# A change to a kernel

A Trainium2 kernel in raw Bass. Each change is traced through the code before it is run; then its result is given, and at the end why.

## The inputs

From the reference program:

~~~python
kernel_name = 'mk_dlrm_tower_d1_rec_r8_b34b01'
~~~

The reference program's inputs, by name, type and shape:

~~~text
r_dense_t: float32 [2048, 256]
ids: int32 [2048, 26]
tbl_0: float32 [1000, 64]
tbl_1: float32 [1000, 64]
tbl_2: float32 [1000, 64]
tbl_3: float32 [125000, 64]
tbl_4: float32 [12500, 64]
tbl_5: float32 [12500, 64]
tbl_6: float32 [12500, 64]
tbl_7: float32 [1000, 64]
tbl_8: float32 [12500, 64]
tbl_9: float32 [12500, 64]
tbl_10: float32 [1000, 64]
tbl_11: float32 [125000, 64]
tbl_12: float32 [125000, 64]
tbl_13: float32 [12500, 64]
tbl_14: float32 [12500, 64]
tbl_15: float32 [1000, 64]
tbl_16: float32 [1250, 64]
tbl_17: float32 [12500, 64]
tbl_18: float32 [1000, 64]
tbl_19: float32 [1000, 64]
tbl_20: float32 [1250, 64]
tbl_21: float32 [1000, 64]
tbl_22: float32 [1000, 64]
tbl_23: float32 [1250, 64]
tbl_24: float32 [1000, 64]
tbl_25: float32 [1250, 64]
W_top1: float32 [768, 512]
b_top1: float32 [512]
W_top2: float32 [512, 256]
b_top2: float32 [256]
W_top3: float32 [256, 1]
L0_rec_Wd: float32 [128, 256]
L0_rec_gd: float32 [128]
L0_rec_bd: float32 [128]
L0_rec_Ws: float32 [128, 64]
L0_rec_gs: float32 [128]
L0_rec_bs: float32 [128]
L0_rec_Wsi: float32 [32, 26]
L0_rec_gsi: float32 [32]
L0_rec_bsi: float32 [32]
L0_rec_Wl: float32 [512, 528]
L0_rec_gl: float32 [512]
L0_rec_bl: float32 [512]
~~~

## The kernel

This version passes the check below. Parts that the changes do not touch are left out, as marked.

~~~python
from contextlib import ExitStack
import numpy as np
import concourse.bass as bass
from concourse import mybir
F32 = mybir.dt.float32
F32R = mybir.dt.float32r
I32 = mybir.dt.int32
ALU = mybir.AluOpType
ACT = mybir.ActivationFunctionType
AX = mybir.AxisListType.X
EPS = 1e-5
VOCAB = [1000, 1000, 1000, 125000, 12500, 12500, 12500, 1000, 12500, 12500, 1000, 125000, 125000,
         12500, 12500, 1000, 1250, 12500, 1000, 1000, 1250, 1000, 1000, 1250, 1000, 1250]
B = 2048
NF = len(VOCAB)
D = 64
E = 128
NP = 32
DD = 256
ML = 512
USED = 384
H1, H2 = 512, 256
SQ = 4
GU = 8
SU = SQ * GU
UB = 4
SB = UB * SU
GB = UB * GU
NB = B // SB
NT = 13
PAIRS = (4, 3, 3, 3)
FIRST = (0, 4, 7, 10)
GN = 2 * NT
NG = NB * GN
HALF = SB // 2
SPAN = 6
UH = SU // 2
UNDER_WAY = 4
SLOTS = NP + 2
KC = 5
NK = 18
ZROW = NP * SLOTS
PACK = 384
ZPAD = 3 + NP * (SLOTS + 1)
COL_SUM, COL_ONE, COL_ONES = 31, 63, 96
def pair_at(p, k):
    row, slot = divmod(p * SLOTS + 2 + p + k, SLOTS)
    if row >= NP or slot < 2 or slot - 2 == row:
        return None
    return max(row, slot - 2), min(row, slot - 2)
def interaction_rows():
    at = [pair_at(p, k + 1) for k in range(NK) for p in range(NP)]
    taken, rows = set(), []
    for pair in at:
        if pair is None or pair in taken:
# ... lines 56 to 64 left out
def landings(j, one, batches):
    return 16 * len(range(one, 2 * PAIRS[j], UNDER_WAY)) * batches
def samples_of(t):
    return 128 * t // NF, (128 * t + 127) // NF
def parts_of_u(j):
    lo, hi = UH * j, UH * j + UH - 1
    parts = []
    for t in range(NT):
        first, last = samples_of(t)
        if first <= hi and last >= lo:
            parts.append((t, max(first, lo), min(last, hi)))
    assert parts[-1][0] < FIRST[j] + PAIRS[j]
    return parts
def dlrm_kernel(nc, a):
    scratch = nc.dram_tensor("products", (NB, 128, GB, SLOTS), F32, kind="Internal").ap()
    with ExitStack() as ctx:
        def sb(name, shape, dt=F32):
            return ctx.enter_context(nc.sbuf_tensor(name, shape, dt))
        def pb(name):
            return ctx.enter_context(nc.psum_tensor(name, [128, 512], F32))
        def sem(name):
            return ctx.enter_context(nc.semaphore(name))
# ... lines 87 to 97 left out
        bias_w = sb("bias_w", [128, E], F32R)
# ... lines 99 to 104 left out
        wy_high = sb("wy_high", [128, E], F32R)
# ... lines 106 to 120 left out
        b1z = sb("b1z", [128, 4])
        w2 = sb("w2", [128, 4, H2])
        b2 = sb("b2", [128, 2])
# ... lines 124 to 126 left out
        wk_high = sb("wk_high", [128, KC, ML], F32R)
        wk_low = sb("wk_low", [128, KC, ML], F32R)
# ... lines 129 to 133 left out
        rows = sb("rows", [128, UB, GU, D])
# ... lines 135 to 141 left out
        ut_high = sb("ut_high", [128, UH * NP], F32R)
        ut_low = sb("ut_low", [128, UH * NP], F32R)
        y_sq = sb("y_sq", [E, SU, NP])
        y_sum = sb("y_sum", [E, SU])
        y_sd = sb("y_sd", [E, SU])
        y_rs = sb("y_rs", [E, SU])
        feat = sb("feat", [E, UB, SU, SLOTS])
# ... lines 149 to 161 left out
        zt_high = sb("zt_high", [128, KC, 128], F32R)
        zt_low = sb("zt_low", [128, KC, 128], F32R)
# ... lines 164 to 169 left out
        h1 = sb("h1", [128, 4, 128])
        h2 = sb("h2", [128, 2, 128])
        y_row = sb("y_row", [1, NB, SB])
        eps_col = sb("eps_col", [128, 1])
        p_t, p_q, p_u, p_z, p_a, p_b = (pb(n) for n in ("p_t", "p_q", "p_u", "p_z", "p_a", "p_b"))
        p_y = ctx.enter_context(nc.psum_tensor("p_y", [128, 1024], F32))
        skew = zb[:, 3:3 + NP * (SLOTS + 1)].rearrange("b (p k) -> b p k", k=SLOTS + 1)
        plain = zb[:, 0:ZROW].rearrange("b (p c) -> b p c", c=SLOTS)
# ... lines 178 to 213 left out
        et_ready = sem("et_ready")
        q_done = sem("q_done")
        q_used = sem("q_used")
# ... lines 217 to 221 left out
        u_done = sem("u_done")
        ut_high_ready = sem("ut_high_ready")
        ut_low_ready = sem("ut_low_ready")
        y_done = sem("y_done")
        sq_ready = sem("sq_ready")
# ... lines 227 to 229 left out
        y_ready = sem("y_ready")
        z_done = sem("z_done")
        zs_ready = sem("zs_ready")
        z_stored = [sem(f"z_stored{m}") for m in range(2)]
# ... lines 234 to 243 left out
        zb_in = [sem(f"zb_in{quarter}") for quarter in range(UB)]
# ... lines 245 to 249 left out
        zt_low_ready = sem("zt_low_ready")
        pack_done = sem("pack_done")
        pack_ready = sem("pack_ready")
        l_done = sem("l_done")
# ... lines 254 to 258 left out
        hz_done = sem("hz_done")
        hz_ready = sem("hz_ready")
        h1_done = sem("h1_done")
        h1_half_done = sem("h1_half_done")
        h1_ready = sem("h1_ready")
        h2_done = sem("h2_done")
        h2_ready = sem("h2_ready")
        out_done = sem("out_done")
        out_ready = sem("out_ready")
        out_stored = sem("out_stored")
        def after(eng, semaphore, count):
            if not isinstance(count, int) or count > 0:
                eng.wait_ge(semaphore, count)
        def stages(n):
            return n < NB, 1 <= n <= NB, 2 <= n
        def iterations(eng, body, peel=False):
            body(0, 0)
            body(1, 1)
            with eng.Fori(2, NB - 1 if peel else NB) as i:
                body(i, 2)
            if peel:
                body(NB - 1, NB - 1)
            body(NB, NB)
            body(NB + 1, NB + 1)
        def present(n, j):
            units, layer, _ = stages(n)
            return units, (layer if j < 1 else units), (layer if j < 2 else units)
        FOLD = ((0, 1, 2), (3, 4))
        assert [c for chunks in FOLD for c in chunks] == list(range(KC))
        N_FIRST, N_X, N_TOP = 5, 3, 5
        block = ctx.enter_context(nc.Block())
        @block.sync
        def _(sp):
# ... lines 292 to 302 left out
            dense = a["dense"].rearrange("(n b) d -> n b d", b=SB)
            def load_dense(i):
                sp.dma_start(dense_x[:], dense[i]).then_inc(dense_x_in, 16)
            def read_quarter(of, quarter):
                sp.sem_inc(read_begun, 1)
                for s in range(SQ):
                    at = 32 * s + GU * quarter
                    sp.dma_start(plain[at:at + GU],
                                 scratch[of, 32 * s:32 * s + 32, GU * quarter:GU * quarter + GU, :].rearrange("p g c -> g p c")
                                 ).then_inc(zb_in[quarter], 16)
            def body(i, n):
                units, layer, top = stages(n)
                for j in range(UB):
# ... lines 316 to 320 left out
                    if present(n, j)[2]:
                        of, quarter = (i - 1 if j < 2 else i), (j - 2) % UB
                        sp.wait_ge(zs_ready, UB * i + j - 1)
                        sp.dma_start(scratch[of, :, GU * quarter:GU * quarter + GU, :],
                                     zs[:, j % 2]).then_inc(z_stored[j % 2], 16)
                        if j < 2:
                            sp.wait_ge(z_stored[j % 2], 32 * i)
                            read_quarter(of, quarter)
                        if j == 3:
                            if layer:
                                sp.wait_ge(zc_ready, 2 * i)
                                sp.sem_inc(read_begun, 1)
                            for m in range(2):
                                sp.wait_ge(z_stored[m], 32 * i + 16)
                                read_quarter(of, m)
            load_dense(0)
# ... lines 337 to 346 left out
            def load_top():
                sp.dma_start(b1[:], a["b1"]).then_inc(top_weights_in, 16)
                sp.dma_start(w1[:, 3:5, :], a["W1"][ML:ML + DD, :].rearrange("(c p) m -> p c m", p=128)
                             ).then_inc(top_weights_in, 16)
                sp.dma_start(w2[:], a["W2"].rearrange("(c p) m -> p c m", p=128)).then_inc(top_weights_in, 16)
                sp.dma_start(b2[:], a["b2"]).then_inc(top_weights_in, 16)
                sp.dma_start(w3[:], a["W3"]).then_inc(top_weights_in, 16)
# ... lines 354 to 359 left out
        def _(pool):
            for n in range(NB):
                for j in range(UB):
                    k = UB * n + j
                    if k < 2:
                        pool.wait_ge(index_ready, k + 1)
                    elif k == UB:
                        pool.wait_ge(index_ready, 3)
                    after(pool, rows_ready, k - UB + 1)
                    for g in range(2 * PAIRS[j]):
                        if g >= UNDER_WAY:
                            pool.wait_ge(gathered[j][g % UNDER_WAY], landings(j, g % UNDER_WAY, n) + 16 * (g // UNDER_WAY))
                        t = FIRST[j] + g // 2
                        pool.indirect_dma_start(
                            out=rows[:, j, g, :], out_offset=None, in_=a["table"],
                            in_offset=bass.IndirectOffsetOnAxis(ap=index[:, n, t, g % 2:g % 2 + 1], axis=0),
                        ).then_inc(gathered[j][g % UNDER_WAY], 16)
        @block.tensor
        def _(pe):
            def hidden_1(n, m, chunks, out, start=True, stop=True):
                for c in chunks:
                    last = nc.tensor.matmul(out, w1[:, c, 128 * m:128 * m + 128],
                                            hz[:, c, :] if c < 3 else dt_all[:, n - 2, c - 3, :],
                                            start=start and c == chunks[0], stop=stop and c == chunks[-1])
                return last
            def turn_z_hat(i):
                pe.wait_ge(z_hat_ready, i - 1)
                for c in range(3):
                    last = nc.tensor.transpose(p_b[:, 128 * c:128 * c + 128], z_hat[:, 128 * c:128 * c + 128], eye[:])
                last.then_inc(hz_done, 1)
            def layer_matmuls(i, n):
                pe.wait_ge(zt_ready, i)
                pe.wait_ge(zt_low_ready, 2 * i - 1)
                if n == 1:
                    pe.wait_ge(top_ready, 1)
                for c in range(KC):
                    nc.tensor.matmul(p_b[:], zt_high[:, c, :], wk_low[:, c, :], start=c == 0, stop=False)
                for c in range(KC):
                    nc.tensor.matmul(p_b[:], zt_high[:, c, :], wk_high[:, c, :], start=False, stop=False)
                pe.wait_ge(zt_low_ready, 2 * i)
                for c in range(KC):
                    last = nc.tensor.matmul(p_b[:], zt_low[:, c, :], wk_high[:, c, :], start=False, stop=c == KC - 1)
                last.then_inc(l_done, 1)
            pe.wait_ge(first_in, 16 * N_FIRST)
            nc.tensor.matmul(p_b[:, 0:D], centre[:], ws[:], start=True, stop=True).then_inc(wc_done, 1)
            pe.wait_ge(eye_in, 16)
            pe.wait_ge(wc_ready, 2)
# ... lines 407 to 416 left out
            def body(i, n):
                units, layer, top = stages(n)
                for j in range(UB):
# ... lines 420 to 465 left out
                    if j == 3 and top and n < NB:
                        pe.wait_ge(h2_ready, 2 * (i - 1))
                        for c in range(2):
                            last = nc.tensor.matmul(p_b[0:1, 256:384], w3[:, c:c + 1], h2[:, c, :],
                                                    start=c == 0, stop=c == 1)
                        last.then_inc(out_done, 1)
                    if lag1:
                        after(pe, y_ready, k - 1)
                        for h in range(2):
                            nc.tensor.matmul(p_y[:, 512 * h:512 * h + 512], bias_w[D * h:D * h + D, :],
                                             bias_c[D * h:D * h + D].rearrange("r s c -> r (s c)"),
                                             start=True, stop=False)
                        pe.wait_ge(ut_high_ready, k)
                        for w in (wy_low, wy_high):
                            for h in range(2):
                                nc.tensor.matmul(p_y[:, 512 * h:512 * h + 512], w[D * h:D * h + D, :],
                                                 ut_high[D * h:D * h + D, :], start=False, stop=False)
                        pe.wait_ge(ut_low_ready, k)
                        for h in range(2):
                            last = nc.tensor.matmul(p_y[:, 512 * h:512 * h + 512], wy_high[D * h:D * h + D, :],
                                                    ut_low[D * h:D * h + D, :], start=False, stop=True)
                        last.then_inc(y_done, 1)
                    if j == 3 and layer:
                        if n == 1:
# ... lines 490 to 502 left out
                        for c in range(2):
                            last = nc.tensor.matmul(p_a[:, 0:E], dt[:, c, :], wd[:, c, :], start=c == 0, stop=c == 1)
                        last.then_inc(x_done, 1)
                    if lag2:
                        pe.wait_ge(y_ready, k - 1)
                        pe.wait_ge(xt_ready, i if j < 2 else i + 1)
                        after(pe, zs_ready, k - 2)
                        for g in range(GU):
# ... lines 511 to 540 left out
                    if j == 2 and top and n < NB:
                        pe.wait_ge(h1_ready, 4 * (i - 1))
                        for m in range(2):
                            for c in range(4):
                                last = nc.tensor.matmul(p_b[:, 128 * m:128 * m + 128],
                                                        w2[:, c, 128 * m:128 * m + 128], h1[:, c, :],
                                                        start=c == 0, stop=c == 3)
                        last.then_inc(h2_done, 1)
                    if j == 0 and n == NB:
                        layer_matmuls(NB - 1, NB - 1)
                    if j == 1 and n == NB:
                        turn_z_hat(NB)
                        pe.wait_ge(dt_ready, 2 * NB)
# ... lines 554 to 565 left out
                    if j == 3 and n == NB:
                        pe.wait_ge(h2_ready, 2 * (NB - 1))
                        for c in range(2):
                            last = nc.tensor.matmul(p_u[0:1, 256:384], w3[:, c:c + 1], h2[:, c, :], start=c == 0, stop=c == 1)
                        last.then_inc(out_done, 1)
                    if j == 3 and layer and n != NB - 1:
                        layer_matmuls(i, n)
                    if j == 0 and n == NB + 1:
                        for m in range(4):
                            hidden_1(NB + 1, m, (3, 4), p_y[:, 512 * (m // 2) + 128 * (m % 2):512 * (m // 2) + 128 * (m % 2) + 128],
                                     start=m % 2 == 0, stop=False)
                        turn_z_hat(NB + 1)
                        pe.wait_ge(hz_ready, NB)
                        for m in range(4):
                            last = hidden_1(NB + 1, m, (0, 1, 2),
                                            p_y[:, 512 * (m // 2) + 128 * (m % 2):512 * (m // 2) + 128 * (m % 2) + 128],
                                            start=False, stop=m % 2 == 1)
                            if m % 2 == 1:
                                last.then_inc(h1_half_done, 1)
                    if j == 2 and n == NB + 1:
                        pe.wait_ge(h1_ready, 4 * NB)
                        for m in range(2):
                            for c in range(4):
                                last = nc.tensor.matmul(p_q[:, 128 * m:128 * m + 128],
                                                        w2[:, c, 128 * m:128 * m + 128], h1[:, c, :],
                                                        start=c == 0, stop=c == 3)
                        last.then_inc(h2_done, 1)
                    if j == 3 and n == NB + 1:
                        pe.wait_ge(h2_ready, 2 * NB)
                        for c in range(2):
                            last = nc.tensor.matmul(p_u[0:1, 256:384], w3[:, c:c + 1], h2[:, c, :], start=c == 0, stop=c == 1)
                        last.then_inc(out_done, 1)
            iterations(pe, body, peel=True)
        @block.scalar
        def _(act):
            def relu_1(m, of):
                nc.scalar.activation(h1[:, m, :], of, ACT.Relu, bias=b1z[:, m:m + 1]).then_inc(h1_ready, 1)
            def relu_2(m, of):
                nc.scalar.activation(h2[:, m, :], of[:, 128 * m:128 * m + 128], ACT.Relu, bias=b2[:, m:m + 1]).then_inc(h2_ready, 1)
            def put_out(i, of):
                nc.scalar.copy(y_row[:, i - 2, :], of[0:1, 256:384]).then_inc(out_ready, 1)
# ... lines 607 to 609 left out
            def body(i, n):
                units, layer, top = stages(n)
                for j in range(UB):
# ... lines 613 to 624 left out
                    if j == 0 and top and n < NB:
                        act.wait_ge(l_var_ready, i - 1)
                        nc.scalar.activation(l_sd[:], l_mv[:, 1:2], ACT.Sqrt, bias=eps_col[:]).then_inc(l_sd_ready, 1)
                    if lag1:
                        act.wait_ge(u_done, k)
                        after(act, y_done, k - 1)
                        nc.scalar.copy(ut_high[:], p_u[:]).then_inc(ut_high_ready, 1)
                    if j == 3 and layer:
                        for quarter in range(UB):
                            act.wait_ge(zb_in[quarter], 64 * i)
                        act.wait_ge(sum_put, i)
                        after(act, pack_done, i - 1)
                        nc.scalar.copy(zc[:, 0:NK * NP].rearrange("b (k p) -> b k p", p=NP), diagonals[:, 0:NK, :]
                                       ).then_inc(zc_ready, 1)
                        nc.scalar.copy(zc[:, NK * NP:].rearrange("b (k p) -> b k p", p=NP), slot_first[:, 0:2, :]
                                       ).then_inc(zc_ready, 1)
                    if j == 3 and n == NB:
                        act.wait_ge(h2_done, NB - 1)
                        after(act, out_done, NB - 2)
                        relu_2(0, p_y[:, 512:])
                        relu_2(1, p_y[:, 512:])
                    if j == 0 and units:
                        act.wait_ge(dt_put, i + 1)
                        after(act, x_done, i)
                        nc.scalar.copy(dt[:].rearrange("d c b -> d (c b)"), p_a[:, 0:DD]).then_inc(dt_ready, 1)
                        nc.scalar.copy(dt_all[:, i].rearrange("d c b -> d (c b)"), p_a[:, 0:DD]).then_inc(dt_ready, 1)
                    if j == 0 and top and n < NB:
                        act.wait_ge(hz_done, i - 1)
# ... lines 653 to 670 left out
                    if j == 3 and layer:
                        act.wait_ge(zt_done, i)
                        after(act, l_done, i - 1)
                        nc.scalar.copy(zt_high[:, 0:4, :].rearrange("r c b -> r (c b)"), p_a[:]).then_inc(zt_ready, 1)
                    if lag1:
                        act.wait_ge(y_done, k)
                        after(act, y_summed, k - 1)
                        nc.scalar.activation(y_sq[:].rearrange("e b p -> e (b p)"), p_y[:], ACT.Square).then_inc(sq_ready, 1)
                    if lag2:
                        act.wait_ge(z_done, k - 1)
                        after(act, z_stored[j % 2], 16 * (2 * i + (j - 2) // 2))
                        nc.scalar.copy(zs[:, j % 2].rearrange("r g c -> r (g c)"), p_z[:, 0:GU * SLOTS]).then_inc(zs_ready, 1)
                    if lag1:
                        act.wait_ge(y_summed, k)
                        nc.scalar.activation(y_sd[:], y_sum[:], ACT.Sqrt, bias=eps_col[:], scale=1.0 / NP).then_inc(y_sd_ready, 1)
                    if j == 0 and units:
# ... lines 687 to 690 left out
                    if (n, j) in ((0, 3), (1, 1)):
                        if n == 1:
                            act.wait_ge(wk_summed, 1)
                        for c in range(KC - 1) if n == 0 else (KC - 1,):
                            act.wait_ge(wk_ready, c + 1)
                            nc.scalar.copy(wk_high[:, c, :], wk[:, c, :]).then_inc(wk_high_ready, 1)
                    if j == 1 and n == NB or j == 0 and n == NB + 1:
                        act.wait_ge(l_var_ready, i - 1)
                        nc.scalar.activation(l_sd[:], l_mv[:, 1:2], ACT.Sqrt, bias=eps_col[:]).then_inc(l_sd_ready, 1)
                        act.wait_ge(hz_done, i - 1)
                        nc.scalar.copy(hz[:].rearrange("d c b -> d (c b)"), p_b[:, 0:USED]).then_inc(hz_ready, 1)
                    if j == 2 and n == NB:
                        act.wait_ge(h1_done, NB - 1)
                        after(act, h2_done, NB - 2)
                        for m in range(4):
                            relu_1(m, p_y[:, 128 * m:128 * m + 128])
                    if j == 3 and n == NB:
                        act.wait_ge(out_done, NB - 1)
                        put_out(NB, p_u)
                    if j == 2 and n == NB + 1:
                        act.wait_ge(h1_half_done, 1)
                        relu_1(0, p_y[:, 0:128])
                        relu_1(1, p_y[:, 128:256])
                        act.wait_ge(h1_half_done, 2)
                        relu_1(2, p_y[:, 512:640])
                        relu_1(3, p_y[:, 640:768])
                    if j == 3 and n == NB + 1:
                        act.wait_ge(h2_done, NB)
                        relu_2(0, p_q)
                        relu_2(1, p_q)
                        act.wait_ge(out_done, NB)
                        put_out(NB + 1, p_u)
            iterations(act, body)
        @block.vector
        def _(dve):
            dve.wait_ge(ids_first_in, 16)
# ... lines 727 to 798 left out
            def prepare_layers(part):
                if part == 0:
                    dve.wait_ge(bl_done, 1)
                    nc.vector.tensor_copy(bl_w1[:], p_b[:, 0:4]).then_inc(bl_ready, 1)
                    dve.wait_ge(w1z_in, 32)
                    for c in range(3):
                        nc.vector.tensor_scalar(w1[:, c, :], w1z[:, c, :], gl_bl[:, 0, c:c + 1], None, ALU.mult
                                                ).then_inc(prepared, 1)
                elif part == 1:
                    dve.wait_ge(wl_in, 16)
                    for c in range(KC):
                        nc.vector.tensor_scalar(wk[:, c, :], wl[:, c, :], pair_x[:, 0, c:c + 1], None, ALU.mult
                                                ).then_inc(wk_ready, 1)
                elif part == 2:
                    dve.wait_ge(fold_done, 1)
                    dve.wait_ge(wk_ready, KC)
                    nc.vector.tensor_tensor(wk[:, KC - 1, :], wk[:, KC - 1, :], p_b[:], ALU.add).then_inc(wk_summed, 1)
                    lower((0, 1))
                elif part == 3:
                    lower((2, 3))
                    dve.wait_ge(top_weights_in, 16 * N_TOP)
                    dve.wait_ge(bl_ready, 1)
                    nc.vector.tensor_tensor(b1z[:], bl_w1[:], b1[:], ALU.add).then_inc(prepared, 1)
                else:
                    lower((4,))
                    dve.wait_ge(prepared, 38)
                    nc.vector.sem_inc(top_ready, 1)
            def lower(chunks):
                for c in chunks:
                    dve.wait_ge(wk_high_ready, c + 1)
                    nc.vector.tensor_tensor(wk_low[:, c, :], wk[:, c, :], wk_high[:, c, :].bitcast(F32), ALU.subtract
                                            ).then_inc(prepared, 1)
            def normalize_layer(i):
                dve.wait_ge(l_done, i - 1)
                nc.vector.bn_stats(l_stat[:], p_b[:]).then_inc(l_stat_ready, 1)
                dve.wait_ge(top_weights_in, 16 * N_TOP)
                dve.wait_ge(l_stat_ready, i - 1)
                nc.vector.bn_aggr(l_mv[:], l_stat[:]).then_inc(l_var_ready, 1)
                dve.wait_ge(l_sd_ready, i - 1)
                nc.vector.reciprocal(l_rs[:], l_sd[:]).then_inc(l_rs_ready, 1)
                dve.wait_ge(l_rs_ready, i - 1)
                nc.vector.tensor_scalar(z_hat[:], p_b[:, 0:USED], l_mv[:, 0:1], l_rs[:], ALU.subtract, ALU.mult
                                ).then_inc(z_hat_ready, 1)
            def body(i, n):
                units, layer, top = stages(n)
                for j in range(UB):
                    k = UB * i + j
                    now, lag1, _ = present(n, j)
                    if j == 0 and top and n < NB or j == 1 and n == NB or j == 0 and n == NB + 1:
                        normalize_layer(i)
                    if lag1:
                        dve.wait_ge(ut_high_ready, k)
                        nc.vector.tensor_tensor(ut_low[:], p_u[:], ut_high[:].bitcast(F32), ALU.subtract).then_inc(ut_low_ready, 1)
                    if now:
                        dve.wait_ge(q_done, k + 1)
# ... lines 854 to 864 left out
                        nc.vector.tensor_tensor(
                            rows_n[:, FIRST[j]:FIRST[j] + PAIRS[j]].rearrange("r t h d -> r (t h) d"), rows[:, j, 0:m, :],
                            rs_e[:, 0:m].unsqueeze(2).to_broadcast([128, m, D]), ALU.mult).then_inc(rows_ready, 1)
                    if j == 3 and layer:
                        dve.wait_ge(pack_done, i)
                        after(dve, l_done, i - 1)
                        nc.vector.tensor_copy(zt_high[:, KC - 1, :], p_b[:, PACK:PACK + 128]).then_inc(pack_ready, 1)
                        dve.wait_ge(pack_ready, i)
                        nc.vector.tensor_tensor(zt_low[:, KC - 1, :], p_b[:, PACK:PACK + 128],
                                                zt_high[:, KC - 1, :].bitcast(F32), ALU.subtract).then_inc(zt_low_ready, 1)
                        dve.wait_ge(zt_ready, i)
                        nc.vector.tensor_tensor(zt_low[:, 0:KC - 1, :].rearrange("r c b -> r (c b)"), p_a[:],
                                                zt_high[:, 0:KC - 1, :].rearrange("r c b -> r (c b)").bitcast(F32),
                                                ALU.subtract).then_inc(zt_low_ready, 1)
                    if lag1:
                        dve.wait_ge(sq_ready, k)
                        nc.vector.tensor_reduce(y_sum[:], y_sq[:], AX, ALU.add).then_inc(y_summed, 1)
                    if j == 0 and units:
                        dve.wait_ge(x_done, i + 1)
                        nc.vector.bn_stats(x_stat[:], p_a[:, 0:E]).then_inc(x_chain, 1)
                        dve.wait_ge(x_weights_in, 16 * N_X)
                        dve.wait_ge(x_chain, 4 * i + 1)
                        nc.vector.bn_aggr(x_mv[:], x_stat[:]).then_inc(x_var_ready, 1)
                    if lag1:
                        dve.wait_ge(y_sd_ready, k)
                        nc.vector.reciprocal(y_rs[:], y_sd[:]).then_inc(y_rs_ready, 1)
                        dve.wait_ge(y_rs_ready, k)
                        after(dve, z_done, k - UB)
                        nc.vector.tensor_tensor(feat[:, (j - 1) % UB, :, 2:SLOTS], p_y[:].rearrange("e (b p) -> e b p", p=NP),
                                                y_rs[:].unsqueeze(2).to_broadcast([E, SU, NP]), ALU.mult).then_inc(y_ready, 1)
                    if j == 0 and units:
                        dve.wait_ge(x_sd_ready, i + 1)
                        nc.vector.reciprocal(x_rs[:], x_sd[:]).then_inc(x_chain, 1)
# ... lines 898 to 910 left out
                        prepare_layers(j - 1 if n == 0 else 2)
                    if n == 1 and 1 <= j < 3:
                        prepare_layers(j + 2)
            iterations(dve, body)
_TABLES = [f"tbl_{f}" for f in range(NF)]
def kernel(**inputs):
    import concourse.bacc as _bacc
# ... lines 918 to 925 left out
    at = np.arange(NT * 128)
# ... lines 927 to 945 left out
    def cols(v):
        return v.reshape(-1, 128).T
# ... lines 948 to 975 left out
    a = {k: nc.dram_tensor(f"in_{k}", v.shape, mybir.dt.from_np(v.dtype), kind="ExternalInput").ap()
         for k, v in arrays.items()}
    a["out"] = nc.dram_tensor("out_y", (B, 1), F32, kind="ExternalOutput").ap()
# ... lines 979 to 982 left out
~~~

## The check

Each version is built for the chip and then run in the instruction-level simulator with its race detector on. The run must end, and the outputs must be finite and agree with the reference within bounds. A version can fail by a data race, a semaphore race, a deadlock, NaN or inf, wrong values, a read of memory that it has not written, or a refusal by the build. The simulator fills memory that was never written with NaN and refuses most reads of bytes that still belong to an earlier tile.

## Change 1, to the kernel above

~~~diff
--- before.py
+++ after.py
@@ -259,7 +259,8 @@
         hz_done = sem("hz_done")
         hz_ready = sem("hz_ready")
         h1_done = sem("h1_done")
-        h1_half_done = sem("h1_half_done")
+        h1_part_done = sem("h1_part_done")
+        h2_part_done = sem("h2_part_done")
         h1_ready = sem("h1_ready")
         h2_done = sem("h2_done")
         h2_ready = sem("h2_ready")
@@ -303,9 +304,9 @@
             dense = a["dense"].rearrange("(n b) d -> n b d", b=SB)
             def load_dense(i):
                 sp.dma_start(dense_x[:], dense[i]).then_inc(dense_x_in, 16)
-            def read_quarter(of, quarter):
+            def read_quarter(of, quarter, rows=range(SQ)):
                 sp.sem_inc(read_begun, 1)
-                for s in range(SQ):
+                for s in rows:
                     at = 32 * s + GU * quarter
                     sp.dma_start(plain[at:at + GU],
                                  scratch[of, 32 * s:32 * s + 32, GU * quarter:GU * quarter + GU, :].rearrange("p g c -> g p c")
@@ -325,7 +326,7 @@
                                      zs[:, j % 2]).then_inc(z_stored[j % 2], 16)
                         if j < 2:
                             sp.wait_ge(z_stored[j % 2], 32 * i)
-                            read_quarter(of, quarter)
+                            read_quarter(of, quarter, range(2) if (n, j) == (NB, 1) else range(SQ))
                         if j == 3:
                             if layer:
                                 sp.wait_ge(zc_ready, 2 * i)
@@ -376,6 +377,8 @@
                         ).then_inc(gathered[j][g % UNDER_WAY], 16)
         @block.tensor
         def _(pe):
+            def y_bank(n, h):
+                return p_y[:, 512 * h:512 * h + 512] if n < NB else (p_t, p_q)[h][:]
             def hidden_1(n, m, chunks, out, start=True, stop=True):
                 for c in chunks:
                     last = nc.tensor.matmul(out, w1[:, c, 128 * m:128 * m + 128],
@@ -387,19 +390,22 @@
                 for c in range(3):
                     last = nc.tensor.transpose(p_b[:, 128 * c:128 * c + 128], z_hat[:, 128 * c:128 * c + 128], eye[:])
                 last.then_inc(hz_done, 1)
-            def layer_matmuls(i, n):
+            def layer_matmuls(i, n, parts=(0, 1, 2)):
                 pe.wait_ge(zt_ready, i)
                 pe.wait_ge(zt_low_ready, 2 * i - 1)
                 if n == 1:
                     pe.wait_ge(top_ready, 1)
-                for c in range(KC):
-                    nc.tensor.matmul(p_b[:], zt_high[:, c, :], wk_low[:, c, :], start=c == 0, stop=False)
-                for c in range(KC):
-                    nc.tensor.matmul(p_b[:], zt_high[:, c, :], wk_high[:, c, :], start=False, stop=False)
-                pe.wait_ge(zt_low_ready, 2 * i)
-                for c in range(KC):
-                    last = nc.tensor.matmul(p_b[:], zt_low[:, c, :], wk_high[:, c, :], start=False, stop=c == KC - 1)
-                last.then_inc(l_done, 1)
+                if 0 in parts:
+                    for c in range(KC):
+                        nc.tensor.matmul(p_b[:], zt_high[:, c, :], wk_low[:, c, :], start=c == 0, stop=False)
+                if 1 in parts:
+                    for c in range(KC):
+                        nc.tensor.matmul(p_b[:], zt_high[:, c, :], wk_high[:, c, :], start=False, stop=False)
+                if 2 in parts:
+                    pe.wait_ge(zt_low_ready, 2 * i)
+                    for c in range(KC):
+                        last = nc.tensor.matmul(p_b[:], zt_low[:, c, :], wk_high[:, c, :], start=False, stop=c == KC - 1)
+                    last.then_inc(l_done, 1)
             pe.wait_ge(first_in, 16 * N_FIRST)
             nc.tensor.matmul(p_b[:, 0:D], centre[:], ws[:], start=True, stop=True).then_inc(wc_done, 1)
             pe.wait_ge(eye_in, 16)
@@ -470,19 +476,23 @@
                                                     start=c == 0, stop=c == 1)
                         last.then_inc(out_done, 1)
                     if lag1:
-                        after(pe, y_ready, k - 1)
+                        if n < NB:
+                            after(pe, y_ready, k - 1)
+                        else:
+                            pe.wait_ge(et_ready, UB * NB)
+                            pe.wait_ge(q_used, UB * NB)
                         for h in range(2):
-                            nc.tensor.matmul(p_y[:, 512 * h:512 * h + 512], bias_w[D * h:D * h + D, :],
+                            nc.tensor.matmul(y_bank(n, h), bias_w[D * h:D * h + D, :],
                                              bias_c[D * h:D * h + D].rearrange("r s c -> r (s c)"),
                                              start=True, stop=False)
                         pe.wait_ge(ut_high_ready, k)
                         for w in (wy_low, wy_high):
                             for h in range(2):
-                                nc.tensor.matmul(p_y[:, 512 * h:512 * h + 512], w[D * h:D * h + D, :],
+                                nc.tensor.matmul(y_bank(n, h), w[D * h:D * h + D, :],
                                                  ut_high[D * h:D * h + D, :], start=False, stop=False)
                         pe.wait_ge(ut_low_ready, k)
                         for h in range(2):
-                            last = nc.tensor.matmul(p_y[:, 512 * h:512 * h + 512], wy_high[D * h:D * h + D, :],
+                            last = nc.tensor.matmul(y_bank(n, h), wy_high[D * h:D * h + D, :],
                                                     ut_low[D * h:D * h + D, :], start=False, stop=True)
                         last.then_inc(y_done, 1)
                     if j == 3 and layer:
@@ -503,8 +513,10 @@
                         for c in range(2):
                             last = nc.tensor.matmul(p_a[:, 0:E], dt[:, c, :], wd[:, c, :], start=c == 0, stop=c == 1)
                         last.then_inc(x_done, 1)
+                    if j == 0 and n == NB:
+                        layer_matmuls(NB - 1, NB - 1, (0, 1))
                     if lag2:
-                        pe.wait_ge(y_ready, k - 1)
+                        pe.wait_ge(y_ready, UB * NB + 1 if (n, j) == (NB, 1) else k - 1)
                         pe.wait_ge(xt_ready, i if j < 2 else i + 1)
                         after(pe, zs_ready, k - 2)
                         for g in range(GU):
@@ -547,7 +559,7 @@
                                                         start=c == 0, stop=c == 3)
                         last.then_inc(h2_done, 1)
                     if j == 0 and n == NB:
-                        layer_matmuls(NB - 1, NB - 1)
+                        layer_matmuls(NB - 1, NB - 1, (2,))
                     if j == 1 and n == NB:
                         turn_z_hat(NB)
                         pe.wait_ge(dt_ready, 2 * NB)
@@ -571,25 +583,21 @@
                     if j == 3 and layer and n != NB - 1:
                         layer_matmuls(i, n)
                     if j == 0 and n == NB + 1:
+                        h1_banks = (p_y[:, 0:128], p_y[:, 512:640], p_t[:, 0:128], p_z[:, 0:128])
                         for m in range(4):
-                            hidden_1(NB + 1, m, (3, 4), p_y[:, 512 * (m // 2) + 128 * (m % 2):512 * (m // 2) + 128 * (m % 2) + 128],
-                                     start=m % 2 == 0, stop=False)
+                            hidden_1(NB + 1, m, (3, 4), h1_banks[m], stop=False)
                         turn_z_hat(NB + 1)
                         pe.wait_ge(hz_ready, NB)
                         for m in range(4):
-                            last = hidden_1(NB + 1, m, (0, 1, 2),
-                                            p_y[:, 512 * (m // 2) + 128 * (m % 2):512 * (m // 2) + 128 * (m % 2) + 128],
-                                            start=False, stop=m % 2 == 1)
-                            if m % 2 == 1:
-                                last.then_inc(h1_half_done, 1)
+                            last = hidden_1(NB + 1, m, (0, 1, 2), h1_banks[m], start=False)
+                            last.then_inc(h1_part_done, 1)
                     if j == 2 and n == NB + 1:
                         pe.wait_ge(h1_ready, 4 * NB)
-                        for m in range(2):
+                        for m, of in enumerate((p_q[:, 0:128], p_a[:, 128:256])):
                             for c in range(4):
-                                last = nc.tensor.matmul(p_q[:, 128 * m:128 * m + 128],
-                                                        w2[:, c, 128 * m:128 * m + 128], h1[:, c, :],
+                                last = nc.tensor.matmul(of, w2[:, c, 128 * m:128 * m + 128], h1[:, c, :],
                                                         start=c == 0, stop=c == 3)
-                        last.then_inc(h2_done, 1)
+                            last.then_inc(h2_part_done, 1)
                     if j == 3 and n == NB + 1:
                         pe.wait_ge(h2_ready, 2 * NB)
                         for c in range(2):
@@ -625,7 +633,7 @@
                     if j == 0 and top and n < NB:
                         act.wait_ge(l_var_ready, i - 1)
                         nc.scalar.activation(l_sd[:], l_mv[:, 1:2], ACT.Sqrt, bias=eps_col[:]).then_inc(l_sd_ready, 1)
-                    if lag1:
+                    if lag1 and n < NB:
                         act.wait_ge(u_done, k)
                         after(act, y_done, k - 1)
                         nc.scalar.copy(ut_high[:], p_u[:]).then_inc(ut_high_ready, 1)
@@ -638,11 +646,6 @@
                                        ).then_inc(zc_ready, 1)
                         nc.scalar.copy(zc[:, NK * NP:].rearrange("b (k p) -> b k p", p=NP), slot_first[:, 0:2, :]
                                        ).then_inc(zc_ready, 1)
-                    if j == 3 and n == NB:
-                        act.wait_ge(h2_done, NB - 1)
-                        after(act, out_done, NB - 2)
-                        relu_2(0, p_y[:, 512:])
-                        relu_2(1, p_y[:, 512:])
                     if j == 0 and units:
                         act.wait_ge(dt_put, i + 1)
                         after(act, x_done, i)
@@ -675,11 +678,20 @@
                     if lag1:
                         act.wait_ge(y_done, k)
                         after(act, y_summed, k - 1)
-                        nc.scalar.activation(y_sq[:].rearrange("e b p -> e (b p)"), p_y[:], ACT.Square).then_inc(sq_ready, 1)
+                        if n < NB:
+                            nc.scalar.activation(y_sq[:].rearrange("e b p -> e (b p)"), p_y[:], ACT.Square).then_inc(sq_ready, 1)
+                        else:
+                            for h, of in enumerate((p_t, p_q)):
+                                nc.scalar.activation(y_sq[:, UH * h:UH * h + UH].rearrange("e b p -> e (b p)"), of[:], ACT.Square
+                                                     ).then_inc(sq_ready, 1)
                     if lag2:
                         act.wait_ge(z_done, k - 1)
                         after(act, z_stored[j % 2], 16 * (2 * i + (j - 2) // 2))
                         nc.scalar.copy(zs[:, j % 2].rearrange("r g c -> r (g c)"), p_z[:, 0:GU * SLOTS]).then_inc(zs_ready, 1)
+                    if j == 3 and n == NB - 1:
+                        act.wait_ge(u_done, UB * NB)
+                        act.wait_ge(y_done, UB * NB - 1)
+                        nc.scalar.copy(ut_high[:], p_u[:]).then_inc(ut_high_ready, 1)
                     if lag1:
                         act.wait_ge(y_summed, k)
                         nc.scalar.activation(y_sd[:], y_sum[:], ACT.Sqrt, bias=eps_col[:], scale=1.0 / NP).then_inc(y_sd_ready, 1)
@@ -699,28 +711,27 @@
                         nc.scalar.activation(l_sd[:], l_mv[:, 1:2], ACT.Sqrt, bias=eps_col[:]).then_inc(l_sd_ready, 1)
                         act.wait_ge(hz_done, i - 1)
                         nc.scalar.copy(hz[:].rearrange("d c b -> d (c b)"), p_b[:, 0:USED]).then_inc(hz_ready, 1)
-                    if j == 2 and n == NB:
-                        act.wait_ge(h1_done, NB - 1)
-                        after(act, h2_done, NB - 2)
-                        for m in range(4):
-                            relu_1(m, p_y[:, 128 * m:128 * m + 128])
+                    if j == 1 and n == NB:
+                        act.wait_ge(z_stored[1], 32 * NB)
+                        for s in range(2, SQ):
+                            at = 32 * s + GU * 3
+                            act.dma_start(plain[at:at + GU],
+                                          scratch[NB - 1, 32 * s:32 * s + 32, GU * 3:GU * UB, :].rearrange("p g c -> g p c")
+                                          ).then_inc(zb_in[3], 16)
                     if j == 3 and n == NB:
                         act.wait_ge(out_done, NB - 1)
                         put_out(NB, p_u)
                     if j == 2 and n == NB + 1:
-                        act.wait_ge(h1_half_done, 1)
+                        act.wait_ge(h1_part_done, 1)
                         relu_1(0, p_y[:, 0:128])
-                        relu_1(1, p_y[:, 128:256])
-                        act.wait_ge(h1_half_done, 2)
-                        relu_1(2, p_y[:, 512:640])
-                        relu_1(3, p_y[:, 640:768])
+                        act.wait_ge(h1_part_done, 3)
+                        relu_1(2, p_t[:, 0:128])
                     if j == 3 and n == NB + 1:
-                        act.wait_ge(h2_done, NB)
+                        act.wait_ge(h2_part_done, 1)
                         relu_2(0, p_q)
-                        relu_2(1, p_q)
                         act.wait_ge(out_done, NB)
                         put_out(NB + 1, p_u)
-            iterations(act, body)
+            iterations(act, body, peel=True)
         @block.vector
         def _(dve):
             dve.wait_ge(ids_first_in, 16)
@@ -828,6 +839,11 @@
                     dve.wait_ge(wk_high_ready, c + 1)
                     nc.vector.tensor_tensor(wk_low[:, c, :], wk[:, c, :], wk_high[:, c, :].bitcast(F32), ALU.subtract
                                             ).then_inc(prepared, 1)
+            def relu_1(m, of):
+                nc.vector.tensor_scalar(h1[:, m, :], of, b1z[:, m:m + 1], 0.0, ALU.add, ALU.max).then_inc(h1_ready, 1)
+            def relu_2(m, of):
+                nc.vector.tensor_scalar(h2[:, m, :], of[:, 128 * m:128 * m + 128], b2[:, m:m + 1], 0.0, ALU.add, ALU.max
+                                        ).then_inc(h2_ready, 1)
             def normalize_layer(i):
                 dve.wait_ge(l_done, i - 1)
                 nc.vector.bn_stats(l_stat[:], p_b[:]).then_inc(l_stat_ready, 1)
@@ -846,7 +862,7 @@
                     now, lag1, _ = present(n, j)
                     if j == 0 and top and n < NB or j == 1 and n == NB or j == 0 and n == NB + 1:
                         normalize_layer(i)
-                    if lag1:
+                    if lag1 and n < NB:
                         dve.wait_ge(ut_high_ready, k)
                         nc.vector.tensor_tensor(ut_low[:], p_u[:], ut_high[:].bitcast(F32), ALU.subtract).then_inc(ut_low_ready, 1)
                     if now:
@@ -865,6 +881,24 @@
                         nc.vector.tensor_tensor(
                             rows_n[:, FIRST[j]:FIRST[j] + PAIRS[j]].rearrange("r t h d -> r (t h) d"), rows[:, j, 0:m, :],
                             rs_e[:, 0:m].unsqueeze(2).to_broadcast([128, m, D]), ALU.mult).then_inc(rows_ready, 1)
+                    if j == 2 and n == NB:
+                        dve.wait_ge(h1_done, NB - 1)
+                        dve.wait_ge(h2_done, NB - 2)
+                        for m in range(4):
+                            relu_1(m, p_y[:, 128 * m:128 * m + 128])
+                    if j == 3 and n == NB:
+                        dve.wait_ge(h2_done, NB - 1)
+                        dve.wait_ge(out_done, NB - 2)
+                        relu_2(0, p_y[:, 512:])
+                        relu_2(1, p_y[:, 512:])
+                    if j == 2 and n == NB + 1:
+                        dve.wait_ge(h1_part_done, 2)
+                        relu_1(1, p_y[:, 512:640])
+                        dve.wait_ge(h1_part_done, 4)
+                        relu_1(3, p_z[:, 0:128])
+                    if j == 3 and n == NB + 1:
+                        dve.wait_ge(h2_part_done, 2)
+                        relu_2(1, p_a)
                     if j == 3 and layer:
                         dve.wait_ge(pack_done, i)
                         after(dve, l_done, i - 1)
@@ -877,8 +911,11 @@
                                                 zt_high[:, 0:KC - 1, :].rearrange("r c b -> r (c b)").bitcast(F32),
                                                 ALU.subtract).then_inc(zt_low_ready, 1)
                     if lag1:
-                        dve.wait_ge(sq_ready, k)
+                        dve.wait_ge(sq_ready, k if n < NB else UB * NB + 1)
                         nc.vector.tensor_reduce(y_sum[:], y_sq[:], AX, ALU.add).then_inc(y_summed, 1)
+                    if j == 3 and n == NB - 1:
+                        dve.wait_ge(ut_high_ready, UB * NB)
+                        nc.vector.tensor_tensor(ut_low[:], p_u[:], ut_high[:].bitcast(F32), ALU.subtract).then_inc(ut_low_ready, 1)
                     if j == 0 and units:
                         dve.wait_ge(x_done, i + 1)
                         nc.vector.bn_stats(x_stat[:], p_a[:, 0:E]).then_inc(x_chain, 1)
@@ -890,8 +927,15 @@
                         nc.vector.reciprocal(y_rs[:], y_sd[:]).then_inc(y_rs_ready, 1)
                         dve.wait_ge(y_rs_ready, k)
                         after(dve, z_done, k - UB)
-                        nc.vector.tensor_tensor(feat[:, (j - 1) % UB, :, 2:SLOTS], p_y[:].rearrange("e (b p) -> e b p", p=NP),
-                                                y_rs[:].unsqueeze(2).to_broadcast([E, SU, NP]), ALU.mult).then_inc(y_ready, 1)
+                        if n < NB:
+                            nc.vector.tensor_tensor(feat[:, (j - 1) % UB, :, 2:SLOTS], p_y[:].rearrange("e (b p) -> e b p", p=NP),
+                                                    y_rs[:].unsqueeze(2).to_broadcast([E, SU, NP]), ALU.mult).then_inc(y_ready, 1)
+                        else:
+                            for h, of in enumerate((p_t, p_q)):
+                                nc.vector.tensor_tensor(feat[:, UB - 1, UH * h:UH * h + UH, 2:SLOTS],
+                                                        of[:].rearrange("e (b p) -> e b p", p=NP),
+                                                        y_rs[:, UH * h:UH * h + UH].unsqueeze(2).to_broadcast([E, UH, NP]),
+                                                        ALU.mult).then_inc(y_ready, 1)
                     if j == 0 and units:
                         dve.wait_ge(x_sd_ready, i + 1)
                         nc.vector.reciprocal(x_rs[:], x_sd[:]).then_inc(x_chain, 1)
@@ -911,7 +955,7 @@
                         prepare_layers(j - 1 if n == 0 else 2)
                     if n == 1 and 1 <= j < 3:
                         prepare_layers(j + 2)
-            iterations(dve, body)
+            iterations(dve, body, peel=True)
 _TABLES = [f"tbl_{f}" for f in range(NF)]
 def kernel(**inputs):
     import concourse.bacc as _bacc
~~~

### Trace

1. Hunks in diff order.
 - Semaphores: `h1_half_done` becomes `h1_part_done`; `h2_part_done` is new.
 - SP: `read_quarter` gets `rows`; at (NB,1) it reads only s = 0, 1.
 - PE: `y_bank` sends the y of n = NB to `p_t`/`p_q`.
 - PE: `layer_matmuls` gets `parts`; at (NB,0) parts 0 and 1 move ahead of lag2, part 2 stays.
 - PE: lag1 waits at NB become `et_ready`, `q_used`; lag2 at (NB,1) waits `y_ready` 65.
 - PE: the last h1 uses four banks, the last h2 uses `p_q` and `p_a`.
 - ACT: the last `ut_high` copy moves to (NB-1,3); Square is split; part of the relus leave; two DMAs are added at (NB,1); the loop is peeled.
 - DVE: gets relus, the moved `ut_low`, a split feature product, and a peeled loop.

2. Constants: SU=32, SB=128, NB=16, UH=16, UB*NB=64. `iterations` with `peel=True` runs n=0, 1, a loop at n=2 for i=2..14, then 15, 16, 17. So `n == NB - 1` is false inside the loop and true once. The 17 bodies' counts in i are unchanged by the peel.

3. Moved `ut_high`. At (15,3) k=63. ACT waits `u_done` 64 and `y_done` 63, then copies `p_u`, giving `ut_high_ready` 64. Is `ut_high` still in use? `y_done` 63 follows PE's last matmul on the old `ut_high` and `ut_low`, and PE completes matmuls in order. DVE waits `ut_high_ready` 64 before overwriting `ut_low`, so both are free.

4. Can that wait hang? The new ACT copy stands after every printed or omitted ACT line of (15,3) except `y_sd`; of the omitted lines 687 to 690, two sit under `j == 0` and two are the branch `n == 1 and j == 3`. DVE's new wait stands after its `now` work, the `zt_low` work and the `y_sum` reduce. ACT's following `y_sd` needs `y_summed` 63, which DVE gave before blocking. PE's printed waits at (15,3) are `y_ready` 62, `zs_ready` 61 and `ut_*_ready` 63, all met earlier. The u matmul of unit 63, which gives `u_done` 64, is in omitted lines; the count `u_done` k for the preceding unit puts it in PE's next body, (16,0). No printed cycle appears.

5. y into `p_t`/`p_q` at (16,0), k=64. PE waits `et_ready` 64 and `q_used` 64. Do those cover the last readers? Their increments lie in omitted lines; one per unit gives exactly 64, but this cannot be confirmed from print. Each half is [128,512] fp32, one 2 KiB bank, with its own `start=True`, as the Trainium skill's PSUM page requires of a group. `ut_high_ready` and `ut_low_ready` 64 come from step 3.

6. Counts after the split. `sq_ready` is 63 after k=63, then two increments make 65; DVE waits `UB * NB + 1` = 65. `y_sq[:, 0:16]` and `[:, 16:32]` each hold 512 elements, covering all of it. `y_ready` likewise reaches 65, and PE at (16,1), which reads feature slot 3, waits 65. At (16,0) it waits 63, the slot-2 feature. The first half alone (64) satisfies neither full wait.

7. Who protects `p_y` now that PE skips `y_ready` at lag1 of (16,0)? Its y no longer writes `p_y`; lag2 of (16,0) waits `y_ready` 63, the last DVE reader of `p_y`. ACT's Square of k=63 precedes that through `y_summed`. The h1 of n=NB is written into `p_y` at (16,1) or later, after that wait.

8. `layer_matmuls` split. Part 0 starts `p_b` at (16,0) after `zt_ready` 15 and `zt_low_ready` 29. In a normal trip the same call runs at (i,3), even earlier relative to its batch, with those same waits. The pack region of `p_b` is read by DVE before `zt_low_ready` 29. Does another start fall in `p_b` before part 2? Lag2's result is read from `p_z`; the printed later `p_b` work for `top` demands `n < NB` or a different j. Lines 511 to 540 are partly unseen. `l_done` is still incremented once, from part 2.

9. DMA split. z store at (16,1): `zs_ready` 64, then `z_stored[1]` reaches 32*16=512. SP issues two reads (32 increments), ACT two more after waiting 512. `zb_in[3]` then totals 64*16=1024, and the zc copy waits `64 * i` = 1024, so all four are needed. Do both queues sharing the semaphore race? Only the full total satisfies the wait; no subset does.
 ACT's destination rows are 88..95 and 120..127; SP's are 24..31 and 56..63, disjoint. Old `zb` reads: SP waited `zc_ready` 30 at (15,3) before the store that raises 512, so ACT's DMA follows them. The source in `scratch` is written before 512. ACT's zs copy precedes its wait, so no self-wait exists. `read_begun` still rises once per call; no waiter on it is printed.

10. DVE relus at (16,2): `h1_done` 15 and `h2_done` 14. The latter frees `h1`. PE's h1 of NB follows `turn_z_hat(NB)`, fed by DVE's normalize at (16,1), earlier in the DVE stream. `h1_ready` goes 56 to 60. At (16,3), `h2_done` 15 comes from PE work that needs only those 60; `out_done` 14 frees `h2`; `h2_ready` becomes 30. DVE then does pack, which does not precede any need of the relus. No cycle there.

11. Operand legality: `tensor_scalar` takes a PSUM input, a [128,1] fp32 scalar, an immediate 0.0, add then max, fp32 SBUF output. One tensor input comes from PSUM, which is allowed. `b1z` is DVE's own, completed by its `prepared` 38 wait; `b2` is loaded, and DVE waits `top_weights_in` 80, all five loads.

12. Last h1. Banks: both of `p_y`, `p_t`, `p_z`. `p_y` bank 0 was read by relu_1 (PE waited `h1_ready` 60), bank 1 by relu_2 (PE waited `h2_ready` 30). `p_t` was released by `y_ready` 65. `p_z`: is the last zs copy done? PE's `layer_matmuls` at (16,3) waits `zt_ready` 16; ACT gave it after `zb_in[3]` 1024, which needs the store that waited `zs_ready` 64. That closes it.
 Reads: ACT takes m=0, 2 at `h1_part_done` 1 and 3; DVE m=1, 3 at 2 and 4. While PE writes m+1 the readers use other banks, so the bank × quadrant collision the PSUM page warns of does not arise. `h1_part_done` 1 also follows PE's preceding h2 reads of `h1`.

13. Last h2: `p_q[:, 0:128]` and `p_a[:, 128:256]`. `p_a` readers end by `zt_low_ready` 32, waited in `layer_matmuls(16)`. `relu_2(1, p_a)` slices 128:256, matching; `relu_2(0, p_q)` slices 0:128. `h1_ready` 64 needs all of ACT's two and DVE's two; `h2_ready` 32 needs both engines' one. ACT's increment follows `put_out(NB, p_u)`, so PE's final write to `p_u` follows that read. No printed wait remains on `h1_half_done` or on `h2_done` 16.

14. Weighing: every printed count agrees with its wait and each reused bank has a release. The riskiest access is y in `p_t`/`p_q`, closed by `pe.wait_ge(et_ready, UB * NB)` and `pe.wait_ge(q_used, UB * NB)`, if those rise once per unit. Unseen users of those banks would make a data race the next likeliest end. The forecast is a pass.

Verdict before the run: it passes the check (chance of passing: 80 in 100).

### Result

The version passed the check. It also gave the right result on a Trainium2 chip.

## Why change 1 passed

A near version failed with a data race:

~~~text
PsumBankConflict: PSUM bank conflict (core 0): Activation READ(p_y) and the earlier DVE READ(p_y) both use PSUM bank 6, partitions 0-31, and nothing orders them: the earlier instruction is DVE instruction #870 and engine Activation is only synchronized with DVE instructions through #869.
[cut]
~~~

From that version to this one (the hunks that bear on the fault; one other is left out):

~~~diff
--- before.py
+++ after.py
@@ -583,23 +584,19 @@
                         layer_matmuls(i, n)
                     if j == 0 and n == NB + 1:
+                        h1_banks = (p_y[:, 0:128], p_y[:, 512:640], p_t[:, 0:128], p_z[:, 0:128])
                         for m in range(4):
-                            hidden_1(NB + 1, m, (3, 4), p_y[:, 512 * (m // 2) + 128 * (m % 2):512 * (m // 2) + 128 * (m % 2) + 128],
-                                     start=m % 2 == 0, stop=False)
+                            hidden_1(NB + 1, m, (3, 4), h1_banks[m], stop=False)
                         turn_z_hat(NB + 1)
                         pe.wait_ge(hz_ready, NB)
                         for m in range(4):
-                            last = hidden_1(NB + 1, m, (0, 1, 2),
-                                            p_y[:, 512 * (m // 2) + 128 * (m % 2):512 * (m // 2) + 128 * (m % 2) + 128],
-                                            start=False, stop=m % 2 == 1)
-                            if m % 2 == 1:
-                                last.then_inc(h1_half_done, 1)
+                            last = hidden_1(NB + 1, m, (0, 1, 2), h1_banks[m], start=False)
+                            last.then_inc(h1_part_done, 1)
                     if j == 2 and n == NB + 1:
                         pe.wait_ge(h1_ready, 4 * NB)
-                        for m in range(2):
+                        for m, of in enumerate((p_q[:, 0:128], p_a[:, 128:256])):
                             for c in range(4):
-                                last = nc.tensor.matmul(p_q[:, 128 * m:128 * m + 128],
-                                                        w2[:, c, 128 * m:128 * m + 128], h1[:, c, :],
+                                last = nc.tensor.matmul(of, w2[:, c, 128 * m:128 * m + 128], h1[:, c, :],
                                                         start=c == 0, stop=c == 3)
-                        last.then_inc(h2_done, 1)
+                            last.then_inc(h2_part_done, 1)
                     if j == 3 and n == NB + 1:
                         pe.wait_ge(h2_ready, 2 * NB)
@@ -726,10 +723,10 @@
                         put_out(NB, p_u)
                     if j == 2 and n == NB + 1:
-                        act.wait_ge(h1_half_done, 1)
+                        act.wait_ge(h1_part_done, 1)
                         relu_1(0, p_y[:, 0:128])
-                        act.wait_ge(h1_half_done, 2)
-                        relu_1(2, p_y[:, 512:640])
+                        act.wait_ge(h1_part_done, 3)
+                        relu_1(2, p_t[:, 0:128])
                     if j == 3 and n == NB + 1:
-                        act.wait_ge(h2_done, NB)
+                        act.wait_ge(h2_part_done, 1)
                         relu_2(0, p_q)
                         act.wait_ge(out_done, NB)
@@ -896,11 +893,11 @@
                         relu_2(1, p_y[:, 512:])
                     if j == 2 and n == NB + 1:
-                        dve.wait_ge(h1_half_done, 1)
-                        relu_1(1, p_y[:, 128:256])
-                        dve.wait_ge(h1_half_done, 2)
-                        relu_1(3, p_y[:, 640:768])
+                        dve.wait_ge(h1_part_done, 2)
+                        relu_1(1, p_y[:, 512:640])
+                        dve.wait_ge(h1_part_done, 4)
+                        relu_1(3, p_z[:, 0:128])
                     if j == 3 and n == NB + 1:
-                        dve.wait_ge(h2_done, NB)
-                        relu_2(1, p_q)
+                        dve.wait_ge(h2_part_done, 2)
+                        relu_2(1, p_a)
                     if j == 3 and layer:
                         dve.wait_ge(pack_done, i)
~~~

The place most easily broken is the last trip, where ACT and DVE now share the ReLUs. In the near version ACT ran `relu_1(0, p_y[:, 0:128])` while DVE ran `relu_1(1, p_y[:, 128:256])`, both released by `h1_half_done` 1. Both read one bank of `p_y`, with no order between the two engines. The message names exactly such a pair: an Activation READ and a DVE READ of `p_y` in PSUM bank 6. Which half of `p_y` that is, the message does not say; the m=2 and m=3 reads at 512 and 640 shared the other bank in the same way.

The deciding rule is in the message and on the Trainium skill's PSUM page: two engines on one bank and quadrant collide, reads against reads and disjoint columns included.

The line that keeps this version right is `h1_banks = (p_y[:, 0:128], p_y[:, 512:640], p_t[:, 0:128], p_z[:, 0:128])`. Each m has its own bank, and `h1_part_done` 1 to 4 releases each reader only after its own bank is finished, while PE moves on to another. The last h2 is split likewise: `p_q[:, 0:128]` for ACT, `p_a[:, 128:256]` for DVE, released by `h2_part_done` 1 and 2. In the unchanged kernel ACT alone did all these reads.

The trace in hindsight. The forecast was right. Step 12 decided it: separate banks, released one at a time, with the collision rule named; step 13 does the same for h2, though it checks slices and counts more than the collision. Step 2 miscounts: trips 0 to 17 are 18 bodies, not 17, though nothing later uses that number. Step 4's list of PE's printed waits at (15,3) is not complete: it leaves out `xt_ready` 16 and `h2_ready` 28, whose increments lie in left-out lines. Recounted: `sq_ready` and `y_ready` end at 63 + 2 = 65, `zb_in[3]` at 64 * 16 = 1024, `h1_ready` at 64, `h2_ready` at 32. Steps 4, 5 and 8 rested partly on left-out lines (the u matmul, the increments of `et_ready` and `q_used`, PE's work inside lag2). The pass settles those doubts for the simulator, and the correct chip result agrees. Step 14 ranked y in `p_t`/`p_q` as riskiest; the near run points instead to the split ReLUs.

To carry over. When PSUM reads done by one engine are divided between ACT and DVE, check that the two read different banks or quadrants, or are ordered, for instance by a semaphore; disjoint columns of one bank and quadrant still collide, even when both only read.
